# A change to a kernel

A Trainium2 kernel in Tile for eight cores. Each change is traced through the code before it is run; then its result is given, and at the end why.

## The inputs

From the reference program:

~~~python
kernel_name = 'mk_seq_postln_d1_jaxref_r8_d602ba'
_drawn_inputs = setup_float32
def setup_float32(seed: int=0):
    np.random.seed(seed)
    _w = jnp.asarray
    def _L0_attn_setup():
        import jax, jax.numpy as jnp
        import numpy as np
        DIM = 128
        N_HEADS = 16
        B, T = (2, 256)
        key = jax.random.key(0)
        ks = jax.random.split(key, 9)
        s = 1.0 / np.sqrt(DIM)
        return {'x': jax.random.normal(ks[0], (B, T, DIM), dtype=jnp.float32), 'Wq': jax.random.normal(ks[1], (DIM, DIM), dtype=jnp.float32) * s, 'bq': jnp.zeros((DIM,), dtype=jnp.float32), 'Wk': jax.random.normal(ks[2], (DIM, DIM), dtype=jnp.float32) * s, 'bk': jnp.zeros((DIM,), dtype=jnp.float32), 'Wv': jax.random.normal(ks[3], (DIM, DIM), dtype=jnp.float32) * s, 'bv': jnp.zeros((DIM,), dtype=jnp.float32), 'Wo': jax.random.normal(ks[4], (DIM, DIM), dtype=jnp.float32) * s, 'bo': jnp.zeros((DIM,), dtype=jnp.float32)}
    _L0_attn_in = _L0_attn_setup()
    def _L0_ffn_setup():
        import jax, jax.numpy as jnp
        import numpy as np
        B, S, D, E, F = (2, 128, 128, 14, 256)
        key = jax.random.key(0)
        k0, k1, k2, k3 = jax.random.split(key, 4)
        h = jax.random.normal(k0, (B, S, D), jnp.float32)
        gate_w = jax.random.normal(k1, (E, D), jnp.float32) * 0.02
        w1 = jax.random.normal(k2, (E, D, F), jnp.float32) * (1.0 / np.sqrt(D).astype(np.float32))
        b1 = jnp.zeros((E, F), jnp.float32)
        w2 = jax.random.normal(k3, (E, F, D), jnp.float32) * (1.0 / np.sqrt(F).astype(np.float32))
        b2 = jnp.zeros((E, D), jnp.float32)
        return {'h': h, 'gate_w': gate_w, 'w1': w1, 'b1': b1, 'w2': w2, 'b2': b2}
    _L0_ffn_in = _L0_ffn_setup()
    _d = {'L0_attn_x': _L0_attn_in['x'], 'L0_attn_Wq': _L0_attn_in['Wq'], 'L0_attn_bq': _L0_attn_in['bq'], 'L0_attn_Wk': _L0_attn_in['Wk'], 'L0_attn_bk': _L0_attn_in['bk'], 'L0_attn_Wv': _L0_attn_in['Wv'], 'L0_attn_bv': _L0_attn_in['bv'], 'L0_attn_Wo': _L0_attn_in['Wo'], 'L0_attn_bo': _L0_attn_in['bo'], 'L0_ffn_gate_w': _L0_ffn_in['gate_w'], 'L0_ffn_w1': _L0_ffn_in['w1'], 'L0_ffn_b1': _L0_ffn_in['b1'], 'L0_ffn_w2': _L0_ffn_in['w2'], 'L0_ffn_b2': _L0_ffn_in['b2']}
    _x0 = _d['L0_attn_x']
    _d['L0_attn_x'] = jax.random.normal(jax.random.fold_in(jax.random.key(0), 1), (8, 512, 128), dtype=_x0.dtype)
    del _x0
    return _d
def setup_float32(seed=0):
    import zlib
    import numpy as np
    out = dict(_drawn_inputs(seed))
    spreads = {'L0_attn_bq': (0.0, 0.63),
     'L0_attn_bk': (0.0, 0.8),
     'L0_attn_bv': (0.0, 0.1),
     'L0_attn_bo': (0.0, 0.1),
     'L0_ffn_b1': (0.0, 0.348),
     'L0_ffn_b2': (0.0, 0.1)}
    factors = {}
    for name, (base, spread) in spreads.items():
        noise = np.random.default_rng([zlib.crc32(name.encode()), seed]).standard_normal(out[name].shape)
        drawn = base * np.exp(spread * noise) if base else spread * noise
        out[name] = jnp.asarray(drawn.astype(out[name].dtype))
    for name, factor in factors.items():
        out[name] = (out[name] * factor).astype(out[name].dtype)
    return out
def setup_inputs():
    return {k: jnp.asarray(v).astype(jnp.bfloat16) for k, v in setup_float32(0).items()}
~~~

## The kernel

This version passes the check below.

~~~python
import math
import concourse.bass as bass
import concourse.tile as tile
import concourse.replica_groups as rg
from concourse import mybir
F32 = mybir.dt.float32
BF = mybir.dt.bfloat16
U32 = mybir.dt.uint32
I32 = mybir.dt.int32
ALU = mybir.AluOpType
ACTF = mybir.ActivationFunctionType
AX = mybir.AxisListType
PSUM = bass.MemoryType.PSUM
ENG = mybir.EngineType
D = 128
T = 512
H = 16
E = 14
F = 256
CQ = 20.0
CK = 8.5
SAFE = 1.0e31
SCALE = 1.0 / math.sqrt(float(D))
EPS = 1e-5
def input_shard_spec():
    return {"L0_attn_x": (("core_a", "core_b", "hbm"), None, None)}
def kernel(tc, ins, outs):
    nc = tc.nc
    out = outs[0]
    x_d = ins["L0_attn_x"]
    with (
        tc.tile_pool(name="const", bufs=1) as cp,
        tc.tile_pool(name="work", bufs=2) as wp,
        tc.tile_pool(name="pt", bufs=6) as ppool,
        tc.tile_pool(name="big", bufs=2, space=PSUM) as big,
        tc.tile_pool(name="small", bufs=2, space=PSUM) as small,
        tc.tile_pool(name="accp", bufs=2, space=PSUM) as accp,
        tc.tile_pool(name="dp", bufs=3, space=bass.MemoryType.DRAM) as dp,
        tc.tile_pool(name="hgp", bufs=7) as hgp,
    ):
        def c(shape, dt, name):
            return cp.tile(shape, dt, name=name)
        xq = c([128, 4, D], BF, "xq")
        wn = c([128, 4, D], BF, "wn")
        brow = c([128, 2, D], BF, "brow")
        xn = c([128, 4, D], BF, "xn")
        gn = c([128, D], BF, "gn")
        b2n = c([128, D], BF, "b2n")
        w1 = c([128, E, F], BF, "w1")
        w1l = c([128, E, F], BF, "w1l")
        w2 = c([128, E, 2, D], BF, "w2")
        bpad = c([128, 2, 2, 8, 16], BF, "bpad")
        wz = c([128, 512], BF, "wz")
        onesq = c([128, 128], BF, "onesq")
        warm = c([1, 2], F32, "warm")
        ident = c([128, 128], BF, "ident")
        wqp = c([128, 2, 2, 8, 16], BF, "wqp")
        hmask = c([128, 8, 128], BF, "hmask")
        va = c([128, 4, H, 9], BF, "va")
        mhalf = c([128, 1], F32, "mhalf")
        econ = c([128, 1], F32, "econ")
        epsc = c([128, 1], F32, "epsc")
        iota = c([128, E], F32, "iota")
        kT = c([128, 2, T], BF, "kT")
        qT = c([128, 2, T], BF, "qT")
        Qm = c([128, 4, H, 128], BF, "Qm")
        xT = c([128, 4, 128], BF, "xT")
        xTf = xT[:].rearrange("p b t -> p (b t)")
        wT = c([128, 2, 128], BF, "wT")
        gT = c([128, E], BF, "gT")
        bqk = c([128, 2], F32, "bqk")
        x1T = c([128, 2, 4, 128], BF, "x1T")
        x1 = c([128, 4, 128], F32, "x1")
        hl = c([128, 2, 4, 128], BF, "hl")
        wTt = c([128, 4, 128], BF, "wTt")
        web = c([128, 2, 128], BF, "web")
        wb = c([128, 3, E, 128], BF, "wb")
        wb3 = c([128, E, 128], BF, "wb3")
        good = c([1, 1], F32, "good")
        chk = c([128, 4, H], F32, "chk")
        ind = c([128, 2, 2, 1024], BF, "ind")
        goods = c([1, 8, 1], F32, "goods")
        least = c([1, 1], I32, "least")
        def load():
            nc.vector.memset(warm[:], 0.0)
            nc.vector.memset(bpad[:], 0.0)
            nc.vector.memset(bpad[0:1, 1, :, :, 8:10], 1.0)
            nc.vector.memset(bpad[0:1, 1, :, :, 10:14], 8.0)
            nc.vector.memset(bpad[0:1, 0, :, :, 10:14], -17.75)
            nc.gpsimd.memset(wz[:], 0.0)
            nc.gpsimd.memset(gn[:], 0.0)
            nc.gpsimd.memset(b2n[:], 0.0)
            nc.vector.memset(brow[:], 0.0)
            nc.scalar.activation(warm[:, 1:2], warm[:, 0:1], ACTF.Exp)
            sy = nc.sync
            sy.dma_start(out=xq[:], in_=x_d[0].rearrange("(p b) d -> p b d", b=4))
            sy.dma_start(out=wn[:, 1], in_=ins["L0_attn_Wk"][:, :])
            sy.dma_start(out=wn[:, 0], in_=ins["L0_attn_Wq"][:, :])
            for t, nm in enumerate(("L0_attn_bq", "L0_attn_bk")):
                sy.dma_start(out=bpad[0:1, t].rearrange("o g h i -> o (g h) i")[:, :, 0:8],
                             in_=ins[nm][:].rearrange("(o a i) -> o a i", o=1, i=8))
            sy.dma_start(out=wn[:, 2], in_=ins["L0_attn_Wv"][:, :])
            sy.dma_start(out=wn[:, 3], in_=ins["L0_attn_Wo"][:, :])
            sy.dma_start(out=brow[0:1, 0], in_=ins["L0_attn_bv"][:].unsqueeze(0))
            sy.dma_start(out=gn[0:E], in_=ins["L0_ffn_gate_w"][:, :])
            sy.dma_start(out=brow[0:1, 1], in_=ins["L0_attn_bo"][:].unsqueeze(0))
            for sp in range(2):
                sy.dma_start(out=xn[sp * 64:(sp + 1) * 64],
                             in_=x_d[0].rearrange("(b a s) d -> s a b d", b=4, s=2)[sp])
            sy.dma_start(
                out=w1l[:],
                in_=ins["L0_ffn_w1"][:, D - 1, :].unsqueeze(0).to_broadcast([128, E, F]),
            )
            sy.dma_start(out=w1[0:127], in_=ins["L0_ffn_w1"][:, 0:127, :].rearrange("e d f -> d e f"))
            sy.dma_start(out=w1[127:128], in_=ins["L0_ffn_b1"][:, :].unsqueeze(0))
            sy.dma_start(out=b2n[0:E], in_=ins["L0_ffn_b2"][:, :])
            sy.dma_start(out=w2[:], in_=ins["L0_ffn_w2"][:, :, :].rearrange("e (f h) d -> f e h d", h=2))
            nc.gpsimd.memset(ident[:], 0.0)
            nc.gpsimd.affine_select(
                out=ident[:], in_=ident[:], pattern=[[-1, 128]], compare_op=ALU.not_equal,
                fill=1.0, base=0, channel_multiplier=1)
            nc.vector.memset(wqp[:], 0.0)
            nc.vector.memset(onesq[:], 1.0)
            nc.vector.memset(hmask[:], 1.0)
            nc.gpsimd.affine_select(
                out=hmask[:], in_=hmask[:], pattern=[[-16, 8], [0, 128]], compare_op=ALU.is_ge,
                fill=0.0, base=0, channel_multiplier=1)
            nc.gpsimd.affine_select(
                out=hmask[:], in_=hmask[:], pattern=[[16, 8], [0, 128]], compare_op=ALU.is_ge,
                fill=0.0, base=15, channel_multiplier=-1)
            nc.vector.memset(va[:], 1.0)
            nc.vector.memset(epsc[:], EPS)
        tiles = [(0, 0, 0), (0, 0, 1), (1, 1, 0), (1, 0, 0), (1, 1, 1), (1, 0, 1)]
        for qb in (2, 3):
            for kb in ([0, 2, 1], [0, 3, 1, 2])[qb - 2]:
                for g in range(2):
                    tiles.append((qb, kb, g))
        sc, pt, av, nav = {}, {}, {}, {}
        def S(i):
            qb, kb, g = tiles[i]
            sc[i] = big.tile([128, 2, 512], F32, tag="b", name="sc")
            for hh in range(2):
                nc.tensor.matmul(
                    sc[i][:, hh], lhsT=kT[:, g, kb * 128:(kb + 1) * 128],
                    rhs=Qm[:, qb, g * 8 + hh * 4:g * 8 + hh * 4 + 4].rearrange("p h t -> p (h t)"),
                    start=True, stop=True)
        def X(i):
            qb, kb, g = tiles[i]
            pt[i] = ppool.tile([128, 8, 128], BF, tag="pt", name="pt")
            nc.scalar.activation(pt[i][:].rearrange("p h t -> p (h t)"),
                                 sc[i][:].rearrange("p a t -> p (a t)"), ACTF.Exp, scale=SCALE)
            if kb == qb:
                pv = pt[i][:].rearrange("p h (s a) -> p h s a", s=2)
                nc.gpsimd.affine_select(
                    out=pv, in_=pv, pattern=[[0, 8], [1, 2], [2, 64]], compare_op=ALU.is_ge,
                    fill=0.0, base=0, channel_multiplier=-1)
        def A(i):
            qb, kb, g = tiles[i]
            first = qb not in av
            nav[qb] = nav.get(qb, 0) + 1
            last = nav[qb] == 2 * qb + 2
            if first:
                av[qb] = accp.tile([128, H, 9], F32, tag="a", name=f"av{qb}")
            for h in range(8):
                nc.tensor.matmul(
                    av[qb][:, g * 8 + h], lhsT=pt[i][:, h], rhs=va[:, kb, g * 8 + h],
                    start=first and h == 0, stop=last and h == 7, skip_group_check=True)
        def ln_rs(r, tag):
            st = wp.tile([128, 6], F32, tag="st", name="st")
            mv = wp.tile([128, 2], F32, tag="mv", name="mv")
            nc.vector.bn_stats(st[:], r)
            nc.vector.bn_aggr(mv[:], st[:])
            rs = wp.tile([128, 1], F32, tag="rs", name="rs")
            nc.vector.tensor_scalar(rs[:], mv[:, 1:2], EPS, None, op0=ALU.add)
            nc.gpsimd.tensor_tensor(rs[:], rs[:], mhalf[:], op=ALU.pow)
            return mv, rs
        muls = []
        def fill():
            if muls:
                muls.pop(0)()
        def post(b, gap=(1, 1, 4, 1, 4), a=None):
            guard = a is None
            a = av[b] if guard else a
            rc = wp.tile([128, H], F32, tag="rc", name="rc")
            nc.vector.reciprocal(rc[:], a[:, :, 8])
            if guard and b < 3:
                nc.vector.tensor_tensor(chk[:, b], a[:, :, 8], rc[:], op=ALU.max)
            an = wp.tile([128, H, 8], BF, tag="an", name="an")
            nc.vector.tensor_tensor(an[:], a[:, :, 0:8], rc[:].unsqueeze(2).to_broadcast([128, H, 8]),
                                    op=ALU.mult)
            if guard and b == 3:
                nc.vector.tensor_tensor(chk[:, b], a[:, :, 8], rc[:], op=ALU.max)
            for _ in range(gap[0]):
                yield
            pat = small.tile([128, 128], BF, tag="s", name="pat")
            nc.tensor.transpose(pat[:], an[:].rearrange("p h i -> p (h i)"), ident[:])
            aT = wp.tile([128, 128], BF, tag="aT", name="aT")
            nc.vector.tensor_copy(aT[:], pat[:])
            for _ in range(gap[1]):
                yield
            po = small.tile([128, 128], F32, tag="s", name="po")
            nc.tensor.matmul(po[:], lhsT=onesq[:], rhs=brow[:, 1], start=True, stop=False)
            nc.tensor.matmul(po[:], lhsT=aT[:], rhs=wT[:, 1], start=False, stop=True)
            r = wp.tile([128, 128], F32, tag="r", name="r")
            nc.vector.tensor_tensor(r[:], po[:], xn[:, b], op=ALU.add)
            mv, rs = ln_rs(r[:], "a")
            if guard:
                fill()
            yield
            late = nc.gpsimd if guard and b == 3 else nc.vector
            late.tensor_scalar(x1[:, b], r[:], mv[:, 0:1], rs[:], op0=ALU.subtract, op1=ALU.mult)
            nc.vector.tensor_scalar(hl[:, 0, b, 0:127], r[:, 0:127], mv[:, 0:1], rs[:],
                                    op0=ALU.subtract, op1=ALU.mult)
            late.tensor_tensor(hl[:, 1, b], x1[:, b], hl[:, 0, b], op=ALU.subtract)
            for _ in range(gap[2] - 1):
                yield
            pxt = small.tile([128, 2, 128], BF, tag="s", name="pxt")
            for s in range(2):
                nc.tensor.transpose(pxt[:, s], hl[:, s, b], ident[:])
            nc.vector.tensor_copy(x1T[:, :, b], pxt[:])
            for _ in range(gap[3]):
                yield
            pl = small.tile([128, E], F32, tag="s", name="pl")
            for s in range(2):
                nc.tensor.matmul(pl[:], lhsT=x1T[:, s, b], rhs=gT[:], start=(s == 0), stop=(s == 1))
            lgt = wp.tile([128, E], F32, tag="lg", name="lg")
            lg = lgt[:]
            nc.vector.tensor_copy(lg, pl[:])
            m8 = wp.tile([128, 8], F32, tag="m8", name="m8")
            i8 = wp.tile([128, 8], U32, tag="i8", name="i8")
            nc.vector.max(m8[:], lg)
            u = wp.tile([128, 1], F32, tag="u", name="u")
            nc.vector.tensor_tensor(u[:], m8[:, 1:2], m8[:, 0:1], op=ALU.subtract)
            nc.gpsimd.tensor_tensor(u[:], econ[:], u[:], op=ALU.pow)
            nc.vector.max_index(i8[:], m8[:], lg)
            ix = wp.tile([128, 2], F32, tag="ix", name="ix")
            nc.vector.tensor_copy(ix[:], i8[:, 0:2])
            if guard:
                fill()
            yield
            dn = wp.tile([128, 1], F32, tag="dn", name="dn")
            nc.vector.tensor_scalar(dn[:], u[:], 1.0, 1e-10, op0=ALU.add, op1=ALU.max)
            nc.vector.reciprocal(dn[:], dn[:])
            slow = guard and b == 3
            if slow:
                yield
            wt = wp.tile([128, 2, E], F32, tag="wt", name="wt")
            nc.vector.tensor_scalar(wt[:, 0], iota[:], ix[:, 1:2], u[:], op0=ALU.is_equal, op1=ALU.mult)
            if slow:
                yield
            nc.vector.scalar_tensor_tensor(out=wt[:, 1], in0=iota[:], scalar=ix[:, 0:1], in1=wt[:, 0],
                                           op0=ALU.is_equal, op1=ALU.add)
            if slow:
                yield
            nc.vector.tensor_scalar(web[:, b % 2, 0:E], wt[:, 1], dn[:], None, op0=ALU.mult)
            for _ in range(gap[4] - 1):
                yield
            pwt = small.tile([128, 128], BF, tag="s", name="pwt")
            nc.tensor.transpose(pwt[:], web[:, b % 2], ident[:])
            nc.vector.tensor_copy(wTt[:, b], pwt[:])
            if b < 3:
                wd = dp.tile([E, 128], BF, tag="wd", name="wd")
                nc.sync.dma_start(out=wd[:], in_=wTt[0:E, b])
                nc.sync.dma_start(out=wb[:, b], in_=wd[:].unsqueeze(0).to_broadcast([128, E, 128]))
            yield
        def check():
            red = wp.tile([128, 1], F32, tag="red", name="red")
            okb = wp.tile([128, 1], BF, tag="okb", name="okb")
            for t in range(2):
                for j, (lim, op) in enumerate(((CQ, ALU.is_ge), (-CQ, ALU.is_le)) if t == 0 else
                                              ((CK, ALU.is_ge), (-CK, ALU.is_le))):
                    nc.vector.tensor_scalar(ind[:, t, j], (qT, kT)[t][:].rearrange("p g n -> p (g n)"), lim, None,
                                            op0=op)
                yield
            pnw = accp.tile([128, 512], F32, tag="a", name="pn")
            pn = pnw[:, 0:1]
            nc.tensor.matmul(pnw[:], lhsT=wz[:, 0:128], rhs=wz[:], start=True, stop=True)
            yield
            for j in range(32):
                nc.tensor.matmul(pn, lhsT=ind[:, j // 16, j // 8 % 2, j % 8 * 128:j % 8 * 128 + 128],
                                 rhs=onesq[:, 0:1], start=(j == 0), stop=(j == 31))
            yield
            nc.vector.tensor_reduce(red[:], chk[:].rearrange("p b h -> p (b h)"), axis=AX.X, op=ALU.max)
            yield
            nc.vector.tensor_scalar(red[:], red[:], SAFE, None, op0=ALU.is_le)
            yield
            nc.vector.scalar_tensor_tensor(out=okb[:], in0=pn, scalar=0.5, in1=red[:],
                                           op0=ALU.is_lt, op1=ALU.mult)
            yield
            pc = small.tile([1, 1], F32, tag="s", name="pc")
            nc.tensor.matmul(pc[:], lhsT=okb[:], rhs=onesq[:, 0:1], start=True, stop=True)
            nc.vector.tensor_copy(good[:], pc[:])
            yield
        def redo():
            ctr = wp.tile([128, 128], BF, tag="ctr", name="ctr")
            cv = ctr[:].rearrange("p (s a) -> p s a", s=2)
            nc.gpsimd.memset(ctr[:], 0.0)
            nc.gpsimd.affine_select(out=cv, in_=cv, pattern=[[1, 2], [2, 64]], compare_op=ALU.is_ge,
                                    fill=-1.0e30, base=0, channel_multiplier=-1)
            L = wp.tile([128, 1024], BF, tag="L", name="L")
            nc.vector.memset(L[:], 0.0)
            for t in range(2):
                for g in range(2):
                    pq = small.tile([128, 512], F32, tag="s", name="pq")
                    nc.tensor.matmul(pq[:], lhsT=wqp[:, t, g].rearrange("p h i -> p (h i)"), rhs=xTf[:, :],
                                     start=True, stop=False, skip_group_check=True)
                    for b in range(4):
                        nc.tensor.matmul(pq[:, b * 128:b * 128 + 128],
                                         lhsT=bpad[:, t, g].rearrange("p h i -> p (h i)"), rhs=onesq[:],
                                         start=False, stop=(b == 3), skip_group_check=True)
                    if t == 1:
                        nc.vector.tensor_copy(kT[:, g], pq[:])
                        continue
                    nc.vector.tensor_copy(qT[:, g].rearrange("p (b s a) -> p b s a", s=2, a=64),
                                          pq[:].rearrange("p (b a s) -> p b s a", s=2, a=64))
                    for b in range(4):
                        nc.vector.tensor_tensor(
                            Qm[:, b, g * 8:g * 8 + 8],
                            qT[:, g, b * 128:b * 128 + 128].unsqueeze(1).to_broadcast([128, 8, 128]),
                            hmask[:], op=ALU.mult)
            for qb in range(4):
                m = wp.tile([128, H], F32, tag="m", name="m")
                w = (qb + 1) * 128
                for h in range(H):
                    sp = small.tile([128, 512], F32, tag="s", name="sp")
                    nc.tensor.matmul(sp[:, 0:w], lhsT=Qm[:, qb, h], rhs=kT[:, h // 8, 0:w],
                                     start=True, stop=False, skip_group_check=True)
                    nc.tensor.matmul(sp[:, w - 128:w], lhsT=ctr[:], rhs=ident[:],
                                     start=False, stop=True, skip_group_check=True)
                    nc.vector.tensor_reduce(m[:, h:h + 1], sp[:, 0:w], axis=AX.X, op=ALU.max)
                nc.vector.tensor_scalar(m[:], m[:], -1.0, None, op0=ALU.mult)
                for g in range(2):
                    mg = m[:, g * 8:g * 8 + 8]
                    nc.vector.tensor_copy(L[:, 8:1024:144], mg)
                    nc.vector.tensor_tensor(L[:, 9:1024:144], mg, L[:, 8:1024:144], op=ALU.subtract)
                    for hh in range(2):
                        z = small.tile([128, 4, 128], F32, tag="s", name="z")
                        for i in range(4):
                            hl_ = hh * 4 + i
                            nc.tensor.matmul(z[:, i], lhsT=L[:, hl_ * 128:hl_ * 128 + 128], rhs=ident[:],
                                             start=(i == 0), stop=(i == 3), skip_group_check=True)
                        q = Qm[:, qb, g * 8 + hh * 4:g * 8 + hh * 4 + 4]
                        nc.vector.tensor_tensor(q, q, z[:], op=ALU.add)
                ra = accp.tile([128, H, 9], F32, tag="a", name="ra")
                for kb in range(qb + 1):
                    for g in range(2):
                        p_ = ppool.tile([128, 8, 128], BF, tag="pt", name="p_")
                        for hh in range(2):
                            s_ = small.tile([128, 512], F32, tag="s", name="s_")
                            nc.tensor.matmul(
                                s_[:], lhsT=kT[:, g, kb * 128:(kb + 1) * 128],
                                rhs=Qm[:, qb, g * 8 + hh * 4:g * 8 + hh * 4 + 4].rearrange("p h t -> p (h t)"),
                                start=True, stop=True)
                            nc.scalar.activation(p_[:, hh * 4:hh * 4 + 4].rearrange("p h t -> p (h t)"), s_[:],
                                                 ACTF.Exp, scale=SCALE)
                        if kb == qb:
                            pv = p_[:].rearrange("p h (s a) -> p h s a", s=2)
                            nc.gpsimd.affine_select(
                                out=pv, in_=pv, pattern=[[0, 8], [1, 2], [2, 64]], compare_op=ALU.is_ge,
                                fill=0.0, base=0, channel_multiplier=-1)
                        for h in range(8):
                            nc.tensor.matmul(
                                ra[:, g * 8 + h], lhsT=p_[:, h], rhs=va[:, kb, g * 8 + h],
                                start=(kb == 0 and g == 0 and h == 0), stop=(kb == qb and g == 1 and h == 7),
                                skip_group_check=True)
                yield qb, ra
        with tc.manual_schedule(engines={ENG.PE, ENG.Activation, ENG.SP, ENG.Pool}):
            load()
            psx = big.tile([128, 4, 128], BF, tag="b", name="psx")
            pwarm = accp.tile([128, 512], F32, tag="a", name="pwarm")
            def dummy(w):
                nc.tensor.matmul(pwarm[:, 0:w], lhsT=wz[:, 0:128], rhs=wz[:, 0:w], start=True, stop=True)
            for _ in range(3):
                dummy(384)
            for b in range(4):
                nc.tensor.transpose(psx[:, b], xq[:, b], ident[:])
            nc.vector.tensor_copy(xT[:, 0].rearrange("p (t b) -> p b t", b=4), psx[:, :, 0:32])
            psw = {}
            for i in (1, 0):
                psw[i] = small.tile([128, 128], BF, tag="s", name="psw")
                nc.tensor.transpose(psw[i][:], wn[:, i], ident[:])
            dummy(256)
            nc.scalar.copy(wqp[:, 1, :, :, 0:8], psw[1][:].rearrange("p (g h i) -> p g h i", g=2, h=8))
            nc.vector.tensor_copy(wqp[:, 0, :, :, 0:8], psw[0][:].rearrange("p (g h i) -> p g h i", g=2, h=8))
            nc.scalar.copy(xTf[:, 128:512].rearrange("p (t b) -> p b t", b=4), psx[:, :, 32:128])
            def wrow(t, g):
                return wqp[:, t, g].rearrange("p h i -> p (h i)")
            def brw(t, g):
                return bpad[:, t, g].rearrange("p h i -> p (h i)")
            ps0 = {}
            for t in (1, 0):
                ps0[t] = accp.tile([128, 2, 128], F32, tag="a", name="ps0")
                for g in range(2):
                    nc.tensor.matmul(ps0[t][:, g], lhsT=wrow(t, g), rhs=xT[:, 0], start=(g == 0), stop=False,
                                     skip_group_check=True)
            for t in (0, 1):
                for g in range(2):
                    nc.tensor.matmul(ps0[t][:, g], lhsT=brw(t, g), rhs=onesq[:], start=False, stop=True,
                                     skip_group_check=True)
            psb = small.tile([128, 2], F32, tag="s", name="psb")
            for k in range(2):
                nc.tensor.matmul(psb[:, k:k + 1], lhsT=brw(1, k),
                                 rhs=onesq[:, 0:1], start=(k == 0), stop=(k == 1), skip_group_check=True)
            nc.scalar.copy(kT[:, :, 0:128], ps0[1][:])
            def clipk(v):
                nc.vector.tensor_scalar(v, v, CK, -CK, op0=ALU.min, op1=ALU.max)
            nc.gpsimd.memset(mhalf[:], -0.5)
            nc.gpsimd.memset(econ[:], math.e)
            nc.gpsimd.memset(web[:], 0.0)
            nc.gpsimd.memset(hl[:, 0, :, 127:128], 1.0)
            nc.gpsimd.iota(iota[:], pattern=[[1, E]], base=0, channel_multiplier=0,
                           allow_small_or_imprecise_dtypes=True)
            nc.scalar.copy(bqk[:], psb[:])
            def mask(qb, g, h0, nh):
                nc.vector.tensor_tensor(
                    Qm[:, qb, g * 8 + h0:g * 8 + h0 + nh],
                    qT[:, g, qb * 128:qb * 128 + 128].unsqueeze(1).to_broadcast([128, nh, 128]),
                    hmask[:, h0:h0 + nh], op=ALU.mult)
            psk = {}
            def proj(t, g):
                psk[t, g] = small.tile([128, 384], F32, tag="s", name="ps")
                nc.tensor.matmul(psk[t, g][:], lhsT=wrow(t, g), rhs=xTf[:, 128:512], start=True, stop=(t == 1),
                                 skip_group_check=True)
                if t == 0:
                    nc.tensor.matmul(psk[t, g][:], lhsT=brw(t, g),
                                     rhs=onesq[:].unsqueeze(1).to_broadcast([128, 3, 128]),
                                     start=False, stop=True, skip_group_check=True)
            for g in range(2):
                nc.vector.tensor_scalar(qT[:, g, 0:128].rearrange("p (s a) -> p s a", s=2),
                                        ps0[0][:, g].rearrange("p (a s) -> p s a", s=2), CQ, -CQ,
                                        op0=ALU.min, op1=ALU.max)
                mask(0, g, 0, 4)
                if g == 0:
                    clipk(kT[:, :, 0:128])
                mask(0, g, 4, 4)
            for g in range(2):
                proj(1, g)
                nc.scalar.activation(kT[:, g, 128:512], psk[1, g][:], ACTF.Identity, bias=bqk[:, g:g + 1])
            S(0)
            proj(0, 0)
            S(1)
            proj(0, 1)
            psw2 = small.tile([128, 2, 128], BF, tag="s", name="psw2")
            for i in range(2):
                nc.tensor.transpose(psw2[:, i], wn[:, 2 + i], ident[:])
            for g in range(2):
                nc.vector.tensor_scalar(qT[:, g, 128:512].rearrange("p (b s a) -> p b s a", s=2, a=64),
                                        psk[0, g][:].rearrange("p (b a s) -> p b s a", s=2, a=64), CQ, -CQ,
                                        op0=ALU.min, op1=ALU.max)
                if g == 0:
                    clipk(kT[:, :, 128:256])
                mask(1, g, 0, 4)
                mask(1, g, 4, 4)
            clipk(kT[:, :, 256:512])
            X(0)
            X(1)
            S(2)
            nc.scalar.copy(wT[:], psw2[:])
            psv = accp.tile([128, 4, 128], F32, tag="a", name="psv")
            for b in range(4):
                nc.tensor.matmul(psv[:, b], lhsT=xT[:, b], rhs=wT[:, 0], start=(b == 0), stop=False,
                                 skip_group_check=True)
                nc.tensor.matmul(psv[:, b], lhsT=onesq[:], rhs=brow[:, 0], start=False, stop=(b == 3),
                                 skip_group_check=True)
            nc.vector.tensor_copy(va[:, :, :, 0:8], psv[:].rearrange("p b (h i) -> p b h i", h=H))
            posts = []
            n = len(tiles)
            avq = []
            clip = check()
            order = [1]
            def step():
                for p in list(posts)[::order[0]]:
                    with tc.high_priority():
                        done = next(p, "end") == "end"
                    if done:
                        posts.remove(p)
            sube = [0]
            subdep = []
            def w1sub():
                e = sube[0]
                if e < E:
                    sube[0] += 1
                    t = nc.vector.tensor_tensor(w1[0:127, e], w1[0:127, e], w1l[0:127, e], op=ALU.subtract)
                    tc.add_manual_dep(
                        t.ins, subdep[0].name,
                        mybir.DependencyInfo(mybir.DependencyClass.NoSync, mybir.DependencyReason.DATA),
                        reason="order")
            def runav(i):
                for d, j in sorted(avq):
                    if d > i:
                        break
                    avq.remove((d, j))
                    A(j)
                    qb = tiles[j][0]
                    if qb == 1 and not subdep:
                        subdep.append(gtc.ins)
                    if nav[qb] == 2 * qb + 2:
                        posts.append(post(qb, ((1, 1, 4, 1, 4), (1, 2, 4, 2, 4), (2, 1, 4, 1, 7), (1, 1, 6, 2, 2))[qb]))
            NP = E // 2
            chunks = [(qb, 1, e0, min(4, E - e0)) for qb in range(4) for e0 in range(0, E, 4)]
            N2 = len(chunks)
            hp, hg, y = {}, {}, {}
            def w1m(k):
                qb, nq, e0, ne = chunks[k]
                hp[k] = big.tile([128, 1024], F32, tag="b", name="hp")
                w = nq * 128
                for i in range(2 * ne):
                    e, fh = divmod(i, 2)
                    nc.tensor.matmul(hp[k][:, i * w:(i + 1) * w], lhsT=w1[:, e0 + e, fh:F:2],
                                     rhs=x1T[:, 0, qb:qb + nq].rearrange("p b t -> p (b t)"),
                                     start=(i * w % 512 == 0), stop=True, skip_group_check=True)
            def gelu(k):
                qb, nq, e0, ne = chunks[k]
                hg[k] = hgp.tile([128, 1024], BF, tag="hg", name="hg")
                w = 2 * ne * nq * 128
                nc.scalar.activation(hg[k][:, 0:w], hp[k][:, 0:w], ACTF.Gelu)
            def yinit(b):
                if True:
                    y[b] = accp.tile([128, 128], F32, tag="a", name="y")
                v = yv(b)
                nc.tensor.matmul(v, lhsT=wTt[:, b], rhs=b2n[:], start=True, stop=False, skip_group_check=True)
                for s in range(2):
                    nc.tensor.matmul(v, lhsT=ident[:], rhs=hl[:, s, b], start=False, stop=False,
                                     skip_group_check=True)
            def yv(b):
                return y[b][:]
            def bcast(k):
                qb, nq, e0, ne = chunks[k]
                wbp = small.tile([128, 4, 128], F32, tag="s", name="wbp")
                for e in range(ne):
                    nc.tensor.matmul(wbp[:, e], lhsT=ident[:, e0 + e:e0 + e + 1].to_broadcast([128, 128]),
                                     rhs=wTt[:, qb], start=(e == 0), stop=(e == ne - 1), skip_group_check=True)
                yield
                nc.scalar.copy(wb3[:, e0:e0 + ne], wbp[:, 0:ne])
                yield
            def mul(k):
                qb, nq, e0, ne = chunks[k]
                v = hg[k][:, 0:ne * 256].rearrange("p (e f t) -> p e f t", e=ne, f=2)
                nc.vector.tensor_tensor(
                    v, v, (wb3[:, e0:e0 + ne] if qb == 3 else wb[:, qb, e0:e0 + ne]).unsqueeze(2).to_broadcast(
                        [128, ne, 2, 128]), op=ALU.mult)
            def w2m(k):
                qb, nq, e0, ne = chunks[k]
                w = nq * 128
                for q in range(nq):
                    for i in range(2 * ne):
                        e, fh = divmod(i, 2)
                        nc.tensor.matmul(
                            yv(qb),
                            lhsT=hg[k][:, i * w + q * 128:i * w + (q + 1) * 128], rhs=w2[:, e0 + e, fh],
                            start=False,
                            stop=(fh == 1 and e0 + e == E - 1), skip_group_check=True)
            def fin(b, o, act):
                r = wp.tile([128, 128], F32, tag="r2", name="r2")
                nc.vector.tensor_scalar(r[:], yv(b), -100.0, 100.0, op0=ALU.max, op1=ALU.min)
                late = nc.vector if act else nc.gpsimd
                late.tensor_tensor(r[:], r[:], x1[:, b], op=ALU.add)
                yield
                st = wp.tile([128, 6], F32, tag="st", name="st")
                mv = wp.tile([128, 2], F32, tag="mv", name="mv")
                nc.vector.bn_stats(st[:], r[:])
                yield
                nc.vector.bn_aggr(mv[:], st[:])
                yield
                rs = wp.tile([128, 1], F32, tag="rs", name="rs")
                if not act:
                    nc.vector.tensor_scalar(rs[:], mv[:, 1:2], EPS, None, op0=ALU.add)
                    nc.gpsimd.tensor_tensor(rs[:], rs[:], mhalf[:], op=ALU.pow)
                else:
                    nc.scalar.activation(rs[:], mv[:, 1:2], ACTF.Sqrt, bias=epsc[:])
                    nc.vector.reciprocal(rs[:], rs[:])
                yield
                late.tensor_scalar(o, r[:], mv[:, 0:1], rs[:], op0=ALU.subtract, op1=ALU.mult)
            for i in range(n):
                if i == n - 1:
                    w1m(0)
                step()
                if i >= 2:
                    X(i)
                if 2 < i + 2 < n:
                    S(i + 2)
                if i == 0:
                    psg = small.tile([128, 128], BF, tag="s", name="psg")
                    nc.tensor.transpose(psg[:], gn[:], ident[:])
                    gtc = nc.vector.tensor_copy(gT[:], psg[:, 0:E])
                if i < 4:
                    mask(2 + i // 2, i % 2, 0, 8)
                if i in (5, 6):
                    next(clip)
                avq.append((i + (3 if tiles[i][0] == tiles[i][1] else 1), i))
                runav(i)
                if i >= 6:
                    w1sub()
        with tc.manual_schedule(engines={ENG.DVE, ENG.PE, ENG.Activation, ENG.SP, ENG.Pool}):
            ob = [c([128, 128], BF, f"ob{b}") for b in range(4)]
            runav(99)
            step()
            w1m(1)
            next(clip)
            bc = []
            fins = []
            order[0] = -1
            for k in range(N2 + 1):
                if k < N2:
                    gelu(k)
                    if bc:
                        next(bc.pop())
                if k == N2:
                    nc.scalar.activation(warm[:, 1:2], warm[:, 0:1], ACTF.Sqrt)
                if k == 0:
                    step()
                if k < 2:
                    muls.append(lambda k=k: mul(k))
                elif k > 2:
                    muls.append(lambda k=k: mul(k - 1))
                for f in fins:
                    next(f, None)
                while k > 3 and muls:
                    fill()
                def down():
                    for j in range(N2):
                        if min(j + 2, max(j + 1, 14)) == k:
                            if j % 4 == 0:
                                yinit(j // 4)
                            w2m(j)
                if k == 13:
                    down()
                if k + 2 < N2:
                    w1m(k + 2)
                step()
                if 7 <= k < 11:
                    bc.append(bcast(k + 5))
                    next(bc[-1])
                while muls:
                    fill()
                if k != 13:
                    down()
                step()
                if k in (0, 2, 3, 4, 6):
                    next(clip)
                if k in (6, 10, 13):
                    fins.append(fin(k // 4 - 1, ob[k // 4 - 1][:], False))
                for f in fins:
                    next(f, None)
            for f in fins:
                for _ in f:
                    pass
            for _ in fin(3, ob[3][:], True):
                pass
        every = [c([64, 7, 2, 128], BF, f"every{h}") for h in range(4)]
        def send(cc, h, o):
            for arm in tc.SwitchCoreId([ENG.Pool, ENG.SP], n=128):
                base = arm.logical - arm.logical % 8
                rank = arm.logical % 8
                phys = [rg.logical_to_physical_core_id(base + k, 0) for k in range(8)]
                masks = [rg.get_dma_mask_from_physical(phys[k], phys[0]) for k in range(8)]
                if rank != 0:
                    peer = rg.CoreAddress.from_physical(phys[0])
                    for sp in range(2):
                        cc.remote_dma(every[h][:, rank - 1, sp], o[sp * 64:(sp + 1) * 64],
                                      remote_sem=cc.sems[h], pid=peer.pnc, routing_id=peer.rid,
                                      dma_engine_mask=masks[rank])
                else:
                    if h == 0:
                        cc.wait_entry_barrier(synchronizes=[every[0][:]])
                    for sp in range(2):
                        nc.sync.dma_start(
                            out=out[0, h * 128:h * 128 + 128, :].rearrange("(a s) d -> s a d", s=2)[sp],
                            in_=o[sp * 64:(sp + 1) * 64])
                    cc.wait_inc(cc.sems[h], 2 * sum(bin(m).count("1") for m in masks[1:]),
                                acquire=[every[h][:]])
                    nc.sync.dma_start(
                        out=out[1:8, h * 128:h * 128 + 128, :].rearrange("r (a s) d -> a r (s d)", s=2),
                        in_=every[h][:].rearrange("a r s d -> a r (s d)"))
        group = [list(range(8))]
        with tc.collective(replica_groups=group, shared_outs=[e[:] for e in every] + [goods[:]], sems=5) as cc:
            inc = cc.remote_dma_broadcast_einops(goods[:], good[:], remote_sem=cc.sems[4], repeat="R p f -> S p R f")
            for h, o in enumerate(ob):
                send(cc, h, o)
            cc.wait_inc(cc.sems[4], inc, acquire=[goods[:]])
        nc.vector.tensor_reduce(least[:], goods[:].rearrange("o r f -> o (r f)"), axis=AX.X, op=ALU.min)
        ok = nc.values_load(least[0:1, 0:1])
        with tc.If(ok < 128, preferred_fallthrough_block=False):
            for qb, ra in redo():
                for _ in post(qb, a=ra[:]):
                    pass
            for k in range(N2):
                w1m(k)
                gelu(k)
                if k >= 12:
                    for _ in bcast(k):
                        pass
                mul(k)
                if k % 4 == 0:
                    yinit(k // 4)
                w2m(k)
                if k % 4 == 3:
                    for _ in fin(k // 4, ob[k // 4][:], False):
                        pass
            with tc.collective(replica_groups=group, shared_outs=[e[:] for e in every], sems=4) as cc:
                for h, o in enumerate(ob):
                    send(cc, h, o)
~~~

## The check

Each version is built for the chip and then run in the instruction-level simulator with its race detector on. The run must end, and the outputs must be finite and agree with the reference within bounds. A version can fail by a data race, a semaphore race, a deadlock, NaN or inf, wrong values, a read of memory that it has not written, or a refusal by the build. The simulator fills memory that was never written with NaN and refuses most reads of bytes that still belong to an earlier tile. Tile gives a tile its slot at its first write; tiles of one tag take their slots in the order in which the code first writes them, while other ready work may be reordered; a deadlock over slots is found when the kernel is built.

## Change 1, to the kernel above

~~~diff
--- before.py
+++ after.py
@@ -177,7 +177,7 @@
         muls = []
         def fill():
             if muls:
-                muls.pop(0)()
+                mul(muls.pop(0))
         def post(b, gap=(1, 1, 4, 1, 4), a=None):
             guard = a is None
             a = av[b] if guard else a
@@ -242,6 +242,8 @@
             nc.vector.tensor_scalar(dn[:], u[:], 1.0, 1e-10, op0=ALU.add, op1=ALU.max)
             nc.vector.reciprocal(dn[:], dn[:])
             slow = guard and b == 3
+            if guard and b == 2:
+                fill()
             if slow:
                 yield
             wt = wp.tile([128, 2, E], F32, tag="wt", name="wt")
@@ -495,7 +497,7 @@
                     if qb == 1 and not subdep:
                         subdep.append(gtc.ins)
                     if nav[qb] == 2 * qb + 2:
-                        posts.append(post(qb, ((1, 1, 4, 1, 4), (1, 2, 4, 2, 4), (2, 1, 4, 1, 7), (1, 1, 6, 2, 2))[qb]))
+                        posts.append(post(qb, ((1, 1, 4, 1, 4), (1, 2, 4, 2, 4), (2, 1, 4, 1, 7), (1, 1, 6, 2, 3))[qb]))
             NP = E // 2
             chunks = [(qb, 1, e0, min(4, E - e0)) for qb in range(4) for e0 in range(0, E, 4)]
             N2 = len(chunks)
@@ -598,25 +600,30 @@
             w1m(1)
             next(clip)
             bc = []
+            nxt = 0
+            gelu(0)
             fins = []
             order[0] = -1
             for k in range(N2 + 1):
-                if k < N2:
-                    gelu(k)
+                if k + 1 < N2:
+                    gelu(k + 1)
                     if bc:
                         next(bc.pop())
                 if k == N2:
                     nc.scalar.activation(warm[:, 1:2], warm[:, 0:1], ACTF.Sqrt)
                 if k == 0:
                     step()
-                if k < 2:
-                    muls.append(lambda k=k: mul(k))
-                elif k > 2:
-                    muls.append(lambda k=k: mul(k - 1))
-                for f in fins:
-                    next(f, None)
-                while k > 3 and muls:
+                while nxt <= min(N2 - 1, 1 if k == 0 else k if k < 10 else k - 1):
+                    muls.append(nxt)
+                    nxt += 1
+                if k < 13:
+                    for f in fins:
+                        next(f, None)
+                while k > 9 and muls:
                     fill()
+                if k >= 13:
+                    for f in fins:
+                        next(f, None)
                 def down():
                     for j in range(N2):
                         if min(j + 2, max(j + 1, 14)) == k:
@@ -631,7 +638,7 @@
                 if 7 <= k < 11:
                     bc.append(bcast(k + 5))
                     next(bc[-1])
-                while muls:
+                while muls and muls[0] < k:
                     fill()
                 if k != 13:
                     down()
~~~

### Trace

1. The hunks, in order.
 - `fill()` now does `mul(muls.pop(0))`, so `muls` holds chunk numbers instead of lambdas.
 - `post`: for `guard and b == 2`, one more `fill()` after the `dn` reciprocal. It touches hg and wb.
 - post(3)'s gap becomes (1,1,6,2,3). This delays its `pwt` (tag "s") and the write of `wTt[:, 3]`.
 - `nxt = 0` and `gelu(0)` come before the loop, and trip k issues `gelu(k + 1)` (tags "hg" and "b").
 - The mul queue has a new bound. The `next(f)` for fins stands before the fill for k < 13 and after it from 13 on. The early flush starts at k > 9.
 - The late flush becomes `while muls and muls[0] < k`.

2. Names. `mul` is defined in the body of `kernel`, inside the first block, and `fill` closes over it. A `fill()` that finds an empty `muls` never looks it up. The first append is in the second block, after `def mul`. Both append and pop use integers, so no lambda is left over.

3. Gelu against hp. Does `gelu(k + 1)` read an hp that was not yet issued? `w1m(0)` is issued at i = 19, `w1m(1)` before the loop, and `w1m(k + 2)` in trip k. In trip 0, gelu(1) reads hp[1], already issued. In trip 7, gelu(8) reads hp[8] from trip 6. In trip 14, gelu(15) reads hp[15] from trip 13. Tag "b" has 2 slots, so hp[k+2] takes the slot of hp[k]. Its reader gelu(k) stands in trip k-1, or before the loop for k = 0. The release therefore precedes the reuse in program order.

4. The hg slots, `bufs=7`. hg[k+1] reuses the slot of hg[k-6], so w2m(k-6) has to stand earlier. `min(j + 2, max(j + 1, 14))` gives j+2 for j up to 12, then 14 for j = 13, 15 for 14 and 16 for 15. In trip 6, gelu(7) needs w2m(0), issued in trip 2. In trip 14, gelu(15) needs w2m(8), issued in trip 10. The extra lookahead leaves slots to spare, and ACT waits on nothing issued later.

5. Count post(3)'s calls. The diagonal tiles 14 and 15 get d = 17 and 18; tile 19 gets d = 20, so `runav(99)` appends post(3). Its calls are:
 - 1 reciprocal, 2 pat, 3 po with `fill`, 4 x1 and hl, 4 to 8 the five yields;
 - 9 pxt, 9 and 10 yields, 11 logits with `fill`, 12 dn, 13 and 14 wt, 15 web;
 - 15 and 16 the yields of gap[4]-1 = 2, 17 pwt and `wTt[:, 3]`, 18 the end.

 Steps: one before the loop (call 1), three in trip 0 (2, 3, 4), then two a trip. Trip 6 does calls 15 and 16; trip 7 does 17 and 18.

6. Does bcast(12) in trip 7 read `wTt[:, 3]` before it is written? In trip 7 the order is `w1m(9)`, `step()` (call 17, `nc.vector.tensor_copy(wTt[:, b], pwt[:])`), then `if 7 <= k < 11:` with `next(bc[-1])`. The write stands just ahead of the read, so Tile records the RAW dependency. The margin is nil, but the order holds. yinit(3) reads it only in trip 14.

7. Post(2). Tiles 9 and 11 have d = 12, so it is appended at i = 12. Steps i = 13 to 19 are calls 1 to 7 and the pre-loop step is call 8. With gap (2,1,4,1,7), call 8 is pxt, call 9 logits with `fill`, call 10 dn with the new `fill`, and call 16 pwt and the wb DMA. Trip 0's first step is call 9, with `muls` still empty. The second step comes after 0 and 1 are queued. With `order[0] = -1`, post(3) call 3 goes first and runs mul(0); post(2) call 10 then runs mul(1). gelu(1) already stands at the top of trip 0, so hg[1] exists.

8. The wb rows those muls read. Post(0) is appended at i = 4, and its call 12 (pwt, wd, wb) falls at i = 16, before mul(0). Post(1) is appended at i = 7; its call 14 is the first step of trip 0, ahead of mul(4). Post(2)'s call 16 is in trip 3, ahead of mul(8), queued in trip 8. Each read follows its DMA write under the same name.

9. Run the queue. Trip 0 adds 0 and 1; trip 1 adds none; trips 2 to 9 add k; trip 10 adds none (bound 9 with nxt = 10); trips 11 to 16 add k-1, so 15 arrives in trip 16. Does every mul(j) precede w2m(j)? 0 and 1 are already done in trip 0. In trip 3 chunk 3 stays queued; in trip 4 post(3)'s call 11 pops it, and w2m(3) is in trip 5. Chunk 4 remains, since 4 < 4 is false, and trip 5 flushes it before w2m(4) in trip 6. Chunk 9 goes out through `while k > 9` in trip 10, and w2m(9) is in trip 11. mul(11) is in trip 12, w2m(11) in 13 even though `down()` is early there. mul(13) is in trip 14 before `down()`, as are 14 in trip 15 and 15 in trip 16. None is lost or doubled.

10. wb3. bcast(12) to bcast(15) open in trips 7 to 10, and their `nc.scalar.copy` stands in trips 8 to 11, under `k + 1 < N2`, which holds there. mul(12) comes in trip 13. Each wbp is copied out before the next is written, and pwt in trip 7 is copied by DVE within call 17, so tag "s" with two slots does not jam.

11. Tag "a" and the fins. y0 takes av3's slot, y1 pnw's (last read by okb in trip 4; y1 starts in trip 6), y2 y0's (read by fin(0) in trip 6; y2 starts in trip 10), and y3 y1's (fin(1), trip 10; y3 in trip 14). fin(2) starts at the end of trip 13, after w2m(11). Its calls 2 to 5 fall in trips 14 and 15; moving them after the fills changes DVE order only. st, mv and rs have no third live tile at once.

12. Cross-engine order. The second block lists all five engines as manual, and every write, release and read above stands in a workable program order. Hence no engine waits on something queued behind its own wait. The operands of mul and gelu are unchanged in shape, dtype and memory, and the redo path calls `post` with guard False, with `muls` empty by then.

13. Weighing. No fault was met. The riskiest new access is bcast(12)'s read of `wTt[:, 3]` in trip 7, closed by the `step()` that stands before `if 7 <= k < 11:`. The early mul(1) is closed by gelu(1) at the top of trip 0. The forecast is that the version passes, with arithmetic unchanged.

Verdict before the run: it passes the check (chance of passing: 92 in 100).

### Result

The version passed the check.

## Why change 1 passed

A near version read memory that it had not written, or went out of bounds:

~~~text
concourse.bass_interp.WorkerFailure: Worker process crashed during simulation: 1 (exit code 1), 2 (exit code 1), 3 (exit code 1), 4 (exit code 1), 5 (exit code 1), 6 (exit code 1), 7 (exit code 1), 8 (exit code 1)
Worker 1 raised RuntimeError: Attempt to read data for sbuf tensor wTt_148 (id: 37) accessed memory that's uninitialized
(The other workers' errors are in this exception's `raised`, and on stderr.)
~~~

From that version to this one:

~~~diff
--- before.py
+++ after.py
@@ -498,5 +498,5 @@
                         subdep.append(gtc.ins)
                     if nav[qb] == 2 * qb + 2:
-                        posts.append(post(qb, ((1, 1, 4, 1, 4), (1, 2, 4, 2, 4), (2, 1, 4, 1, 7), (1, 1, 6, 2, 4))[qb]))
+                        posts.append(post(qb, ((1, 1, 4, 1, 4), (1, 2, 4, 2, 4), (2, 1, 4, 1, 7), (1, 1, 6, 2, 3))[qb]))
             NP = E // 2
             chunks = [(qb, 1, e0, min(4, E - e0)) for qb in range(4) for e0 in range(0, E, 4)]
~~~

The tightest place is `wTt[:, 3]`, written by post(3) and read by `bcast(12)`. With the gap `(1, 1, 6, 2, 3)`, post(3)'s write `nc.vector.tensor_copy(wTt[:, b], pwt[:])` falls in call 17. Call 1 comes before the loop, calls 2 to 4 in trip 0, then two calls a trip, so calls 17 and 18 land in trip 7. Call 17 is the `step()` after `w1m(k + 2)`, directly ahead of `bc.append(bcast(k + 5))` and `next(bc[-1])`. The write is traced first, so Tile orders the read after it.

The near version differs only in a last entry of 4. That adds one yield, and the write moves to call 18, trip 7's second `step()`, after `bcast(12)` has issued its matmuls with `rhs=wTt[:, qb]`. Its message names `wTt` as uninitialized, which fits that read. A read traced before any write has no writer to wait for; this rule comes from the code and the message. In the kernel before the change the entry was 2, so the write was call 16, in trip 6.

The other risk also closes: each `mul(j)` stands before `w2m(j)`, and `gelu(1)` stands before the early `mul(1)`.

On a chip. No chip run of this version is shown, and a pass in the simulator leaves that open.

The trace in hindsight. Step 6 decided it, resting on step 5's call count: the write in call 17 just precedes `bcast(12)` in trip 7, and "The margin is nil" is what the near version bears out, failing one yield later. Recounted and holding: post(2) call 10 in trip 0, post(1) call 14, post(0) call 12 at i = 16, the queue of step 9, the seven hg slots, and fin(2)'s calls 2 to 5 in trips 14 and 15. Step 12's general claim that no engine waits behind itself was argued rather than walked queue by queue; the pass settles it for the simulator. The redo path's behaviour on data is not shown by the messages.

To carry over. When a change lengthens a generator that is advanced by interleaved `step()` calls, count the call that holds each write and compare its place in the trip with the first read of those bytes, since one extra yield can move the write behind the read.
